# Start of the second sweep: engine choice for splitting the right operands, timing of the left sums, and which batches use split words

A Trainium2 kernel in Tile, reviewed for correctness before it was run.

## The reference

~~~python
import numpy as np
import jax
import jax.numpy as jnp
def _softmax(x, axis=-1):
    return jax.nn.softmax(x, axis=axis)
def _gelu(x):
    return jax.nn.gelu(x, approximate=True)
def _silu(x):
    return jax.nn.silu(x)
def _sigmoid(x):
    return jax.nn.sigmoid(x)
def _layernorm(x, axis=-1, eps=1e-5):
    m = jnp.mean(x, axis=axis, keepdims=True)
    v = jnp.var(x, axis=axis, keepdims=True)
    return (x - m) / jnp.sqrt(v + eps)
def _scatter_add(tgt, idx, src, axis=0):
    return tgt.at[idx].add(src)
def _segment_sum(src, seg, n):
    return jax.ops.segment_sum(src, seg, n)
kernel_name = 'mk_adj_preln_d1_adj_768_5037e4'
def setup_inputs(seed: int = 0):
    np.random.seed(seed)
    _w = jnp.asarray
    def _rec_inputs():
        import jax
        import jax.numpy as jnp
        _gk = jax.random.key(seed)
        x = -0.001003 + 1 * jax.random.normal(jax.random.fold_in(_gk, 1), (64, 256, 768), jnp.float32)
        _a = jax.random.bernoulli(jax.random.fold_in(_gk, 2), 0.015625, (64, 256, 256))
        adj = _a.astype(jnp.int32)
        return x, adj
    x, adj = _rec_inputs()
    def _L0_gnn_setup():
        import jax, jax.numpy as jnp
        import numpy as np
        B, L, H = (8, 256, 768)
        R = 128
        NUM_REL = 80
        NUM_BASE = NUM_REL // 2
        key = jax.random.key(seed)
        ks = jax.random.split(key, 12)
        s = 0.02
        E = jax.random.normal(ks[3], (NUM_REL, R), jnp.float32) * s
        E = E.at[0].set(0.0)
        return {'hidden_states': jax.random.normal(ks[0], (B, L, H), jnp.float32), 'heads': jax.random.randint(ks[1], (B, L, L), 0, 2), 'rels': jax.random.randint(ks[2], (B, L, L), 0, NUM_BASE), 'E': E, 'Wadj': jax.random.normal(ks[4], (H, H), jnp.float32) * s, 'badj': jnp.zeros((H,), jnp.float32), 'Wrev': jax.random.normal(ks[5], (H, H), jnp.float32) * s, 'brev': jnp.zeros((H,), jnp.float32), 'Wself': jax.random.normal(ks[6], (H, H), jnp.float32) * s, 'bself': jnp.zeros((H,), jnp.float32), 'Wr': jax.random.normal(ks[7], (H, R), jnp.float32) * s, 'br': jnp.zeros((H,), jnp.float32), 'Wrr': jax.random.normal(ks[8], (H, R), jnp.float32) * s, 'brr': jnp.zeros((H,), jnp.float32)}
    _L0_gnn_all = _L0_gnn_setup()
    _L0_gnn_in = {k: v for k, v in _L0_gnn_all.items() if k in ('E', 'Wadj', 'badj', 'Wrev', 'brev', 'Wself', 'bself', 'Wr', 'br', 'Wrr', 'brr', )}
    del _L0_gnn_all
    return {
        "x": x,
        "adj": adj,
        "L0_gnn_E": _L0_gnn_in["E"],
        "L0_gnn_Wadj": _L0_gnn_in["Wadj"],
        "L0_gnn_badj": _L0_gnn_in["badj"],
        "L0_gnn_Wrev": _L0_gnn_in["Wrev"],
        "L0_gnn_brev": _L0_gnn_in["brev"],
        "L0_gnn_Wself": _L0_gnn_in["Wself"],
        "L0_gnn_bself": _L0_gnn_in["bself"],
        "L0_gnn_Wr": _L0_gnn_in["Wr"],
        "L0_gnn_br": _L0_gnn_in["br"],
        "L0_gnn_Wrr": _L0_gnn_in["Wrr"],
        "L0_gnn_brr": _L0_gnn_in["brr"],
    }
def reference(x, adj, L0_gnn_E, L0_gnn_Wadj, L0_gnn_badj, L0_gnn_Wrev, L0_gnn_brev, L0_gnn_Wself, L0_gnn_bself, L0_gnn_Wr, L0_gnn_br, L0_gnn_Wrr, L0_gnn_brr):
    import jax
    import jax.numpy as jnp
    def _L0_gnn_ref(hidden_states, heads, rels, E, Wadj, badj, Wrev, brev, Wself, bself, Wr, br, Wrr, brr):
        import jax, jax.numpy as jnp
        import numpy as np
        B, L, H = (8, 256, 768)
        R = 128
        NUM_REL = 80
        NUM_BASE = NUM_REL // 2
        hs = hidden_states
        adj = heads.astype(hs.dtype)
        radj = jnp.swapaxes(adj, 1, 2)
        deg = adj.sum(-1)
        rdeg = radj.sum(-1)
        deg_c = jnp.where(deg > 0, deg, 1.0)
        rdeg_c = jnp.where(rdeg > 0, rdeg, 1.0)
        ctx = jnp.matmul(adj, hs @ Wadj.T + badj) / deg_c[..., None]
        ctx = ctx + jnp.matmul(radj, hs @ Wrev.T + brev) / rdeg_c[..., None]
        ctx = ctx + hs @ Wself.T + bself
        agg = jnp.einsum('bij,bijr->bir', adj, E[rels])
        rel = agg @ Wr.T + br * deg[..., None]
        rr = jnp.swapaxes(rels, 1, 2) + NUM_BASE
        rr = jnp.where(rr > NUM_BASE, rr, 0)
        ragg = jnp.einsum('bij,bijr->bir', radj, E[rr])
        rel = rel + ragg @ Wrr.T + brr * rdeg[..., None]
        return ctx + rel
    h = jnp.maximum(_layernorm(x, axis=-1), 0.0)
    x = x + _L0_gnn_ref(h, adj, adj, L0_gnn_E, L0_gnn_Wadj, L0_gnn_badj, L0_gnn_Wrev, L0_gnn_brev, L0_gnn_Wself, L0_gnn_bself, L0_gnn_Wr, L0_gnn_br, L0_gnn_Wrr, L0_gnn_brr)
    return x
~~~

## The kernel before

This version passed the check below.

~~~python
from contextlib import ExitStack
import concourse.bass as bass
import concourse.tile as tile
from concourse import mybir
from concourse.bass import ts
from concourse.masks import make_identity
from concourse._compat import with_exitstack
F32 = mybir.dt.float32
F32R = mybir.dt.float32r
BF16 = mybir.dt.bfloat16
I32 = mybir.dt.int32
AF = mybir.ActivationFunctionType
ALU = mybir.AluOpType
AX = mybir.AxisListType
P = 128
EPS = 1e-5
NMEAN, RSTD, RDEG, RRDEG = 8, 9, 10, 11
FIRST = -4096
STEP = 4096.0
PRODUCTS = {
    5: ("b0+b1", "+10"),
    7: ("a1+a2", "+22"),
    9: ("a0+a2", "+20"),
    15: ("b1+b2", "+11"),
    10: ("b2-a1", "+22 -11"),
    11: ("a1", "-12 +22 +10"),
    2: ("a2+b2", "+21 -01 -22"),
    3: ("a1+b1", "+12 -02 -11"),
    8: ("a1+b0+b1", "+02 -10"),
    6: ("a0+a2+b2", "+01 -20"),
    4: ("b2", "+21 -11 -20"),
    14: ("a0+a1+b0+b1", "-02"),
    12: ("a0+a2+b0+b2", "-01"),
    13: ("a0", "-00 +20 +02"),
    1: ("b0", "-00 +10 +01"),
}
LEFT1 = {
    "b0+b1": ("b0", ALU.add, "b1", "t0"),
    "b2-a1": ("b2", ALU.subtract, "a1", "t1"),
    "a1+b1": ("a1", ALU.add, "b1", "t2"),
    "a1+b0+b1": ("a1+b1", ALU.add, "b0", "b0"),
    "a0+a1+b0+b1": ("a0", ALU.add, "a1+b0+b1", "b1"),
    "a2+b2": ("a2", ALU.add, "b2", "a2"),
}
LEFT2 = {
    "a0+a2": ("a0", ALU.add, "a2", "a0"),
    "a1+a2": ("a1", ALU.add, "a2", "a1"),
    "a0+a2+b2": ("a0+a2", ALU.add, "b2", "a2"),
    "b1+b2": ("b1", ALU.add, "b2", "b1"),
    "a0+a2+b0+b2": ("b0", ALU.add, "a0+a2+b2", "a0+a2"),
}
ROWS = ((0, 1, None), (1, 2, None), (0, None, 2), (0, 2, 0), (1, None, 1), (1, 1, 0))
ORDER1 = (
    (5, "y", None, ((1, 1, 0),)),
    (10, "z", None, ((1, 1, 2),)),
    (8, "y", None, ((1, 1, 2),)),
    (11, "w", None, ((-1, 0, 2),)),
    (14, "y", 2, ((-1, 0, 2),)),
    (3, "w", 1, ((1, 1, 2),)),
    (13, "y", 3, ((-1, 0, 0),)),
    (2, "z", 0, ((1, 0, 1),)),
)
ORDER2 = (
    (7, "v", None, None),
    (9, "x", None, ((1, 0, 0),)),
    (15, "u", None, None),
    (7, "v", None, ((1, 0, 1, 2),)),
    (6, "x", None, ((1, 0, 1),)),
    (15, "u", None, ((1, 1, 1, 2),)),
    (4, "t", None, None),
    (12, "x", 4, ((-1, 1, 1),)),
    (4, "t", None, ((-1, 0, 1), (1, 1, 1))),
    (9, "x", None, None),
    (1, "x", 5, ((-1, 1, 0),)),
)
WORDS = {9: (5, 10), 7: (8, 11), 15: (14, 3), 4: (13, 2)}
LEFT_WORDS = (("x", "t0"), ("a", "a", "t1"), ("adj", "row", "t2"))
@with_exitstack
def kernel_body(
    ctx: ExitStack,
    tc: tile.TileContext,
    x: bass.AP,
    x_t: bass.AP,
    adj: bass.AP,
    e_t: bass.AP,
    wadj_t: bass.AP,
    wrev_t: bass.AP,
    wself_t: bass.AP,
    wr_t: bass.AP,
    wrr_t: bass.AP,
    bias: bass.AP,
    out: bass.AP,
):
    nc = tc.nc
    B, L, H = x.shape
    NREL = e_t.shape[1]
    NBASE = NREL // 2
    C = L // P
    F = H // P
    HO = H // 2
    NB = H // 3
    NROW = 5
    x_v = x.rearrange("b (c p) d -> b p c d", p=P)
    xt_v = x_t.rearrange("b (f p) i -> b p f i", p=P)
    adj_v = adj.rearrange("b (c p) s j -> b p c s j", p=P)
    out_v = out.rearrange("b (c p) d -> b p c d", p=P)
    const = ctx.enter_context(tc.tile_pool(name="const", bufs=1))
    ident = const.tile([P, P], F32, name="ident")
    make_identity(nc, ident)
    ones = const.tile([P, 1], F32, name="ones")
    nc.vector.memset(ones, 1.0)
    half = const.tile([P, C], F32, name="half")
    nc.vector.memset(half, -0.5)
    others = const.tile([P, B], F32, name="others")
    flag = const.tile([1, 1], I32, name="flag")
    def main_path(main: ExitStack):
        pool1 = main.enter_context(tc.tile_pool(name="pool1", bufs=1))
        pool2 = main.enter_context(tc.tile_pool(name="pool2", bufs=2))
        pool3 = main.enter_context(tc.tile_pool(name="pool3", bufs=3))
        dram = main.enter_context(tc.tile_pool(name="dram", bufs=3, space=bass.MemoryType.DRAM))
        kept = main.enter_context(tc.tile_pool(name="kept", bufs=1, space=bass.MemoryType.DRAM))
        ps3 = main.enter_context(tc.tile_pool(name="ps3", bufs=3, space=bass.MemoryType.PSUM))
        ps2 = main.enter_context(tc.tile_pool(name="ps2", bufs=2, space=bass.MemoryType.PSUM))
        ps1 = main.enter_context(tc.tile_pool(name="ps1", bufs=1, space=bass.MemoryType.PSUM))
        W = {n: pool1.tile([P, F, NB], F32, name=f"w{n}") for n in PRODUCTS}
        rows = pool1.tile([P, len(ROWS), NB], F32R, name="rows")
        hilo = pool1.tile([P, 2, C, H], F32R, tag="hilo", name="hilo")
        xT = pool1.tile([P, F, L], F32, tag="xT", name="xT")
        tok = [pool1.tile([P, C, NROW], F32, name=f"tok{i}") for i in range(2)]
        cols = [pool1.tile([P, C, 64], F32, name=f"cols{i}") for i in range(2)]
        def load_weights(products):
            for n in products:
                right = PRODUCTS[n][1]
                k, o = int(right[1]), int(right[2])
                v = (wadj_t, wrev_t, wself_t)[k].rearrange("(f p) o -> p f o", p=P)
                nc.sync.dma_start(W[n], v[:, :, ts(o, NB)])
        single = {right[1:]: n for n, (_, right) in PRODUCTS.items() if len(right) == 3}
        turned = set()
        def turn(n):
            if PRODUCTS[n][1][0] == "-" and n not in turned:
                nc.scalar.activation(W[n], W[n], AF.Copy, scale=-1.0)
                turned.add(n)
        def combine_weights(n, eng):
            first, *others = PRODUCTS[n][1].split()
            if not others:
                turn(n)
            for k, other in enumerate(others):
                m = single[other[1:]]
                turn(m)
                if other[0] == PRODUCTS[m][1][0]:
                    if first[0] == "-" and k == 0:
                        eng.tensor_tensor(W[n], W[m], W[n], op=ALU.subtract)
                    else:
                        eng.tensor_tensor(W[n], W[n], W[m], op=ALU.add)
                else:
                    assert first[0] == "+" or k > 0
                    eng.tensor_tensor(W[n], W[n], W[m], op=ALU.subtract)
        R = {}
        def load_rows():
            sizes = {"full": len(ROWS) * NB, "brow": H, "pick": 2 * P, "eT": NREL}
            work = pool2.tile([P, sum(sizes.values())], F32, tag="X", name="rows_work")
            wr = pool2.tile([P, 2, H], F32, tag="Xs", name="rows_wr")
            at = 0
            for n, size in sizes.items():
                R[n] = work[:, at : at + size]
                at += size
            for k in range(2):
                R[f"wr{k}"] = wr[:, k, :]
            nc.gpsimd.memset(work[:, : at - NREL], 0.0)
            R["full"] = R["full"].rearrange("p (k n) -> p k n", n=NB)
            R["pick"] = R["pick"].rearrange("p (k n) -> p k n", n=P)
            brow = R["brow"]
            nc.sync.dma_start(R["eT"], e_t)
            nc.sync.dma_start(R["wr0"], wr_t)
            nc.sync.dma_start(R["wr1"], wrr_t)
            for q in range(4):
                nc.sync.dma_start(brow[q * 32 : q * 32 + NROW, :], bias)
        def prepare_rows():
            eT, brow, pick = (R[n] for n in ("eT", "brow", "pick"))
            wr = R["wr0"], R["wr1"]
            for k, at in ((0, 1), (1, NBASE + 1)):
                to = pick[:, k, :].rearrange("p (q r) -> p q r", q=4)[:, :, 3 + k]
                nc.scalar.activation(to, eT[:, at : at + 1].to_broadcast([P, 4]), AF.Copy)
            for n in range(2):
                pr = ps2.tile([P, 512], F32, tag="pa", name=f"pr{n}")
                for k in range(2):
                    nc.tensor.matmul(pr[:, :HO], pick[:, k, :], wr[k][:, ts(n, HO)], start=(k == 0), stop=(k == 1))
                nc.vector.tensor_add(brow[:, ts(n, HO)], brow[:, ts(n, HO)], pr[:, :HO])
        def place_rows():
            brow, full = R["brow"], R["full"]
            hi = W[1].bitcast(F32R)
            for c in range(C):
                at = slice(c * 64, (c + 1) * 64)
                for k, (of, plus, minus) in enumerate(ROWS):
                    if of == c and minus is None:
                        nc.scalar.activation(full[at, k, :], brow[at, ts(plus, NB)], AF.Copy)
                    elif of == c and plus is None:
                        nc.scalar.activation(full[at, k, :], brow[at, ts(minus, NB)], AF.Copy, scale=-1.0)
                    elif of == c:
                        nc.gpsimd.tensor_tensor(
                            full[at, k, :], brow[at, ts(plus, NB)], brow[at, ts(minus, NB)], op=ALU.subtract
                        )
            nc.scalar.activation(hi, full, AF.Copy)
            nc.gpsimd.tensor_tensor(rows, full, hi.bitcast(F32), op=ALU.subtract)
            for q in (0, 2):
                at = slice(q * 32, (q + 1) * 32)
                nc.scalar.activation(rows[at], hi[at].bitcast(F32), AF.Copy)
        S = [{} for _ in range(B)]
        def load_x(b):
            s = S[b]
            s["x"] = pool1.tile([P, C, H], F32, tag="x", name=f"x_{b}")
            nc.sync.dma_start(s["x"], x_v[b])
        def load_adj(b):
            s = S[b]
            s["adj"] = pool1.tile([P, C, 2, L], I32, tag="adj", name=f"adj_{b}")
            nc.sync.dma_start(s["adj"], adj_v[b])
        def load_xt(b):
            s = S[b]
            nc.sync.dma_start(xT, xt_v[b])
        def load_sums(b, sweep):
            s = S[b]
            s["o"] = pool2.tile([P, C, H], F32, tag="o", name=f"o{sweep}_{b}")
            nc.sync.dma_start(s["o"], x_v[b] if sweep == 1 else s["sums"])
        def store_sums(b, c, sweep):
            s = S[b]
            if sweep == 1 and "sums" not in s:
                s["sums"] = kept.tile([P, C, H], F32, name=f"sums_{b}")
            to = s["sums"] if sweep == 1 else out_v[b]
            nc.sync.dma_start(to[:, c, :], s["o"][:, c, :])
        def degrees(b):
            s = S[b]
            t = tok[b % 2]
            s["a"] = pool2.tile([P, C, 2, L], F32R, tag="a", name=f"a_{b}")
            s["squares"] = pool2.tile([P, C], F32, tag="squares", name=f"squares_{b}")
            for c in range(C):
                for k in range(2):
                    nc.scalar.activation(s["a"][:, c, k, :], s["adj"][:, c, k, :], AF.Copy, accum_out=t[:, c, 4 - k : 5 - k])
                junk = pool1.tile([P, L], BF16, tag="junk", name=f"junk_{b}_{c}")
                nc.scalar.activation(junk, s["adj"][:, c, 1, :], AF.Square, accum_out=s["squares"][:, c : c + 1])
        def statistics(b):
            s = S[b]
            t, v = tok[b % 2], cols[b % 2]
            stats = pool2.tile([P, C, 2, 6], F32, tag="stats", name=f"stats_{b}")
            for c in range(C):
                for n in range(2):
                    nc.vector.bn_stats(stats[:, c, n, :], s["x"][:, c, ts(n, HO)])
                nc.vector.bn_aggr(v[:, c, NMEAN : RSTD + 1], stats[:, c, :, :])
            nc.vector.tensor_scalar(v[:, :, RSTD], v[:, :, RSTD], EPS, None, op0=ALU.add)
            nc.gpsimd.tensor_tensor(v[:, :, RSTD], v[:, :, RSTD], half, op=ALU.pow)
            nc.vector.tensor_scalar(v[:, :, NMEAN], v[:, :, NMEAN], -1.0, None, op0=ALU.mult)
            rest = pool2.tile([P, C], F32, tag="rest", name=f"rest_{b}")
            nc.vector.scalar_tensor_tensor(
                rest, s["squares"], 1.0, t[:, :, 3], op0=ALU.mult, op1=ALU.subtract, accum_out=others[:, b : b + 1]
            )
            nc.vector.tensor_scalar(t[:, :, 0:2], t[:, :, 3:5], 0.0, None, op0=ALU.is_gt)
            nc.vector.tensor_scalar(v[:, :, RDEG : RRDEG + 1], t[:, :, 3:5], 1.0, None, op0=ALU.max)
            nc.vector.reciprocal(v[:, :, RDEG : RRDEG + 1], v[:, :, RDEG : RRDEG + 1])
            to = v.rearrange("p c (k r) -> p c k r", k=2)[:, :, :, :NROW]
            nc.vector.tensor_copy(to, t.unsqueeze(2).to_broadcast([P, C, 2, NROW]))
        def spread(b):
            s = S[b]
            v = cols[b % 2]
            pt = ps1.tile([P, P], F32, tag="pt", name=f"pt_{b}")
            nc.tensor.transpose(pt, v.rearrange("p c k -> p (c k)"), ident)
            line = pool2.tile([P, P], F32, tag="line", name=f"line_{b}")
            nc.scalar.activation(line, pt, AF.Copy)
            s["tokT"] = pool3.tile([P, P], F32R, tag="tokT", name=f"tokT_{b}")
            nc.scalar.activation(s["tokT"], line, AF.Copy)
            d = dram.tile([4, C, P], F32, tag="d", name=f"d_{b}")
            for c in range(C):
                nc.sync.dma_start(d[:, c, :], line[c * 64 + NMEAN : c * 64 + RRDEG + 1, :])
            s["row"] = pool1.tile([P, 4, L], F32, tag="row", name=f"row_{b}")
            nc.sync.dma_start(
                s["row"].rearrange("p k i -> p (k i)"), d.rearrange("k c p -> (k c p)").partition_broadcast(P)
            )
            s["line"] = kept.tile([P, P], F32, name=f"kept_line_{b}")
            nc.sync.dma_start(s["line"], line)
        def normalise(b, c, last):
            s = S[b]
            v = cols[b % 2]
            rstd = v[:, c, RSTD : RSTD + 1]
            hx, hi, lo = (v[:, c, :] for v in (s["x"], hilo[:, 0], hilo[:, 1]))
            if last:
                nc.vector.scalar_tensor_tensor(lo, hx, rstd, hi.bitcast(F32), op0=ALU.mult, op1=ALU.subtract)
            else:
                nc.scalar.activation(hx, hx, AF.Relu, bias=v[:, c, NMEAN : NMEAN + 1])
                nc.scalar.activation(hi, hx, AF.Copy, scale=rstd)
        def new_left(b, sweep):
            s = S[b]
            third = sweep == 2 and b % 3 == 0 and b > 0
            s["X"] = (pool1 if third else pool2).tile(
                [P, F, 2, L], F32, tag="hilo" if third else "X", name=f"X{sweep}_{b}"
            )
            s["Xs"] = (pool1 if third else pool2).tile([P, F, L], F32, tag="xT" if third else "Xs", name=f"Xs{sweep}_{b}")
            s["L"] = {f"{'ab'[c]}{k}": s["X"][:, :, k, ts(c, P)] for c in range(C) for k in range(2)}
            s["L"] |= {f"{'ab'[c]}2": s["Xs"][:, :, ts(c, P)] for c in range(C)}
        def store_left(b):
            s = S[b]
            for n, many in (("X", 2), ("Xs", 1)):
                s["kept_" + n] = kept.tile([P, F, many, L], F32, name=f"kept_{n}_{b}")
                nc.scalar.dma_start(s["kept_" + n], s[n] if many > 1 else s[n].unsqueeze(2))
        def self_features(b):
            s = S[b]
            row = s["row"]
            parts = ((nc.gpsimd, 0, F),) if b > 0 else ((nc.gpsimd, 0, F // 2), (nc.vector, F // 2, F))
            for eng, f0, f1 in parts:
                for k, op in ((0, ALU.add), (1, ALU.mult)):
                    v = xT[:, f0:f1, :]
                    eng.tensor_tensor(v, v, row[:, k : k + 1, :].to_broadcast([P, f1 - f0, L]), op=op)
            nc.scalar.activation(s["Xs"], xT, AF.Relu)
        def aggregate(b, f):
            s = S[b]
            pa = ps2.tile([P, 512], F32, tag="pa", name=f"pa_{b}_{f}")
            k = 0
            for c in range(C):
                for part in range(2):
                    nc.tensor.matmul(
                        pa, hilo[:, part, c, ts(f, P)], s["a"][:, c, :, :].rearrange("p s i -> p (s i)"),
                        start=(k == 0), stop=(k == 2 * C - 1),
                    )
                    k += 1
            nc.vector.tensor_mul(
                s["X"][:, f, :, :].rearrange("p s i -> p (s i)"), pa, s["row"][:, 2:4, :].rearrange("p s i -> p (s i)")
            )
        def combine_left(b, name, eng=None):
            L = S[b]["L"]
            x, op, y, home = {**LEFT1, **LEFT2}[name]
            if home in L:
                L[name] = L[home]
            else:
                L[name] = pool1.tile([P, F, P], F32, tag=home, name=f"{name}_{b}")
            (eng or nc.gpsimd).tensor_tensor(L[name], L[x], L[y], op=op)
        left_words, right_words = {}, {}
        def split_left(b, n):
            value = S[b]["L"][PRODUCTS[n][0]]
            words = []
            for tag in LEFT_WORDS[len(left_words) % 3]:
                many = 2 if tag == "x" else 1
                pool = pool2 if tag == "a" else pool1
                t = pool.tile([P, many, F, P], F32R, tag=tag, name=f"words{len(words)}_{n}_{b}")
                words += [t[:, k] for k in range(many)]
            top = pool2.tile([P, F, P], F32, tag="top", name=f"top{n}_{b}")
            nc.vector.tensor_scalar(top.bitcast(I32), value.bitcast(I32), FIRST, None, op0=ALU.bitwise_and)
            nc.scalar.activation(words[0], top, AF.Copy)
            nc.vector.tensor_tensor(words[1], value, top, op=ALU.subtract)
            nc.vector.scalar_tensor_tensor(words[2], words[1].bitcast(F32), -STEP, top, op0=ALU.mult, op1=ALU.add)
            left_words[b, n] = words
        def split_right(n):
            work = pool1.tile([P, 2, F, NB], F32, tag="hilo", name=f"work{n}")
            top, rest = work[:, 0], work[:, 1]
            nc.vector.tensor_scalar(top.bitcast(I32), W[n].bitcast(I32), FIRST, None, op0=ALU.bitwise_and)
            nc.gpsimd.tensor_tensor(rest, W[n], top, op=ALU.subtract)
            first, others, diff = (
                pool1.tile([P, F, NB], F32R, tag=f"w{m}", name=f"w{n}_{k}")
                for k, m in enumerate((WORDS[n][0], n, WORDS[n][1]))
            )
            nc.scalar.activation(first, top, AF.Copy)
            nc.scalar.activation(others, rest, AF.Copy, scale=STEP)
            nc.vector.scalar_tensor_tensor(diff, top, -1.0 / STEP, rest, op0=ALU.mult, op1=ALU.add)
            right_words[n] = first, others, diff
        def product_first(b, n, ps):
            l, r = left_words[b, n], right_words[n]
            for k in range(2):
                for f in range(F):
                    nc.tensor.matmul(
                        ps, l[k][:, f, :], r[k][:, f, :], start=(k == 0 and f == 0), stop=(k == 1 and f == F - 1)
                    )
            nc.scalar.activation(ps, ps, AF.Copy, scale=1.0 + 1.0 / STEP)
        def product(b, n, ps, start, row=None):
            words = (b, n) in left_words
            if words:
                l, r, start = left_words[b, n][2], right_words[n][2], False
            else:
                l, r = S[b]["L"][PRODUCTS[n][0]], W[n]
            for f in range(F):
                nc.tensor.matmul(
                    ps, l[:, f, :], r[:, f, :], start=(start and f == 0), stop=(row is None and f == F - 1),
                    skip_group_check=not start,
                )
            if row is not None:
                nc.tensor.matmul(ps, S[b]["tokT"], rows[:, row, :], start=False, stop=True, skip_group_check=not start)
        def add_out(b, ps, sign, c, n, many=1):
            o = S[b]["o"][:, c, n * NB : (n + many) * NB]
            if many > 1:
                o = o.rearrange("p (k n) -> p k n", k=many)
                ps = ps.unsqueeze(1).to_broadcast([P, many, NB])
            if sign > 0:
                nc.vector.tensor_add(o, o, ps)
            else:
                nc.vector.tensor_sub(o, o, ps)
        def multiply(b, n, bank, row, reads, sweep):
            banks = S[b].setdefault(f"banks{sweep}", {})
            if reads is None and (b, n) not in left_words:
                return
            start = bank not in banks
            if start:
                pool, tag = (ps1, "xy"[b % 2] if bank == "x" else bank) if bank in ("x", "y") else (ps3, "q")
                banks[bank] = pool.tile([P, 512], F32, tag=tag, name=f"{bank}{sweep}_{b}")[:, :NB]
            if reads is None:
                product_first(b, n, banks[bank])
                return
            product(b, n, banks[bank], start, row)
            for read in reads:
                add_out(b, banks[bank], *read)
        def flag_others():
            total = pool1.tile([P, 1], F32, name="total")
            nc.vector.tensor_reduce(total, others, AX.X, ALU.add)
            pf = ps1.tile([P, P], F32, tag="pt", name="pf")
            nc.tensor.matmul(pf[:1, :1], total, ones[:, :1], start=True, stop=True)
            nc.vector.tensor_scalar(flag, pf[:1, :1], 1.0, None, op0=ALU.min)
        def start():
            load_x(0)
            load_adj(0)
            load_xt(0)
            load_weights((5,))
            degrees(0)
            statistics(0)
            spread(0)
            load_rows()
            load_weights((10, 15, 8))
            load_adj(1)
            load_sums(0, 1)
            for c in range(C):
                normalise(0, c, False)
                normalise(0, c, True)
            load_x(1)
            load_weights((7, 11, 14, 3, 13, 9, 2, 12))
            new_left(0, 1)
            self_features(0)
            for f in range(F):
                aggregate(0, f)
            prepare_rows()
            load_xt(1)
            store_left(0)
            degrees(1)
            load_adj(2)
            combine_left(0, "b0+b1")
            combine_left(0, "b2-a1", nc.vector)
            combine_left(0, "a1+b1")
            combine_left(0, "a1+b0+b1")
            combine_weights(10, nc.vector)
        def first_step(k):
            if k == 0:
                turn(14)
            if k < len(ORDER1) - 2 and ORDER1[k + 2][0] != 14:
                combine_weights(ORDER1[k + 2][0], nc.vector)
            if k == 1:
                statistics(1)
            if k == 2:
                place_rows()
                spread(1)
            if k == 3:
                for c in range(C):
                    normalise(1, c, False)
                    normalise(1, c, True)
                load_x(2)
        def others_of_step(M, A, N, k):
            if A is not None:
                if k == 0:
                    new_left(A, 1)
                    self_features(A)
                for f in ((0, 1), (2, 3), (4,), (5,))[k] if 0 <= k < 4 else ():
                    aggregate(A, f)
                if k == 3:
                    store_left(A)
            if N is not None:
                if k == 0:
                    degrees(N)
                if k == 1:
                    statistics(N)
                    load_xt(N)
                if k == 2 and N + 1 < B:
                    load_adj(N + 1)
                if k == 3:
                    spread(N)
                if k == 4:
                    for c in range(C):
                        normalise(N, c, False)
                if k in (5, 6):
                    normalise(N, k - 5, True)
                if k == 6 and N + 1 < B:
                    load_x(N + 1)
        def step1(t):
            M, A, N = t, t + 1, t + 2
            A, N = (b if b < B else None for b in (A, N))
            wait = {0: 4, 1: 2}.get(t, 0)
            if A is not None:
                load_sums(A, 1)
            for k, product_of in enumerate(ORDER1):
                if t == 0:
                    first_step(k)
                if k == 2:
                    combine_left(M, "a0+a1+b0+b1")
                if k == 3:
                    combine_left(M, "a2+b2")
                multiply(M, *product_of, 1)
                for at in range(k, k + 1 if k + 1 < len(ORDER1) else k + 1 + wait):
                    others_of_step(M, A, N, at - wait)
                if t == B - 1 and k == 2:
                    flag_others()
                    load_sums(0, 2)
                    front2(0)
                if k == 5:
                    store_sums(M, 1, 1)
            if t == 1:
                for n in (12, 6, 4, 1):
                    combine_weights(n, nc.vector)
            if A is not None:
                for name in ("b0+b1", "b2-a1", "a1+b1", "a1+b0+b1"):
                    combine_left(A, name)
            store_sums(M, 0, 1)
        def front2(b):
            s = S[b]
            new_left(b, 2)
            nc.scalar.dma_start(s["X"], s["kept_X"])
            nc.scalar.dma_start(s["Xs"], s["kept_Xs"][:, :, 0, :])
            line = pool2.tile([P, P], F32, tag="line", name=f"line2_{b}")
            nc.sync.dma_start(line, s["line"])
            s["line2"] = line
        def step2(t):
            M, A = t, t + 1
            s = S[M]
            if A < B:
                load_sums(A, 2)
            if M > 0 and M + 2 < B:
                front2(M + 2)
            if M == 0:
                front2(1)
            s["tokT"] = pool3.tile([P, P], F32R, tag="tokT", name=f"tokT2_{M}")
            nc.scalar.activation(s["tokT"], s["line2"], AF.Copy)
            for k, (n, *how) in enumerate(ORDER2):
                b = A if (n, how[-1]) == (9, None) else M
                if k == (2 if M == 0 else 0):
                    combine_left(M, "a0+a2+b0+b2")
                if k == 0 and A < B:
                    ahead2(A)
                if b < B:
                    multiply(b, n, *how, 2)
                if M == 0 and n in WORDS and how[-1] is not None:
                    split_right(n)
                if k == 1 and M > 0:
                    split_left(M, 4)
                if A < B and k in (3, 5, 8):
                    split_left(A, {3: 9, 5: 7, 8: 15}[k])
                if how[-1] and n == 4:
                    store_sums(M, 0, 2)
            store_sums(M, 1, 2)
            if M == 0 and B > 2:
                front2(2)
        def ahead2(b):
            for name in ("a0+a2", "a1+a2", "a0+a2+b2", "b1+b2"):
                combine_left(b, name)
        nc.scalar.activation(half[:, :1], half[:, :1], AF.Copy)
        for i in range(2):
            nc.vector.memset(tok[i], 1.0)
            nc.vector.memset(cols[i], 0.0)
        start()
        for t in range(B):
            step1(t)
            if t == 0:
                load_weights((6, 4, 1))
        ahead2(0)
        for t in range(B):
            step2(t)
    def general_path(sub: ExitStack):
        pool1 = sub.enter_context(tc.tile_pool(name="g1", bufs=1))
        psum = sub.enter_context(tc.tile_pool(name="gp", bufs=2, space=bass.MemoryType.PSUM))
        w_sb = [pool1.tile([P, F, H], F32, name=f"g_w{i}") for i in range(3)]
        for t, src in zip(w_sb, (wadj_t, wrev_t, wself_t)):
            nc.sync.dma_start(t, src.rearrange("(f p) o -> p f o", p=P))
        brow = pool1.tile([NROW, H], F32, name="g_brow")
        nc.sync.dma_start(brow, bias)
        eT = pool1.tile([P, NREL], F32, name="g_eT")
        nc.sync.dma_start(eT, e_t)
        wide = pool1.tile([P, P], F32, name="g_ones")
        nc.vector.memset(wide, 1.0)
        ew = pool1.tile([NREL, 2, H], F32, name="g_ew")
        for s, src in enumerate((wr_t, wrr_t)):
            w = pool1.tile([P, H], F32, name=f"g_wr{s}")
            nc.sync.dma_start(w, src)
            for n in range(2):
                pe = psum.tile([P, 512], F32, tag="po", name=f"g_pe{s}{n}")
                nc.tensor.matmul(pe[:NREL, :HO], eT, w[:, ts(n, HO)], start=True, stop=True)
                nc.vector.tensor_copy(ew[:, s, ts(n, HO)], pe[:NREL, :HO])
        with tc.For_i(0, B, 1) as b:
            x_sb = pool1.tile([P, C, H], F32, name="g_x")
            nc.sync.dma_start(x_sb, x_v[b])
            adj_sb = pool1.tile([P, C, 2, L], I32, name="g_adj")
            nc.sync.dma_start(adj_sb, adj_v[b])
            val = pool1.tile([P, C, 2, L], F32, name="g_val")
            nc.vector.tensor_copy(val, adj_sb)
            stats = pool1.tile([P, C, 2, 6], F32, name="g_stats")
            mv = pool1.tile([P, C, 2], F32, name="g_mv")
            h = pool1.tile([P, C, H], F32, name="g_h")
            for c in range(C):
                for n in range(2):
                    nc.vector.bn_stats(stats[:, c, n, :], x_sb[:, c, ts(n, HO)])
                nc.vector.bn_aggr(mv[:, c, :], stats[:, c, :, :])
            nc.vector.tensor_scalar(mv[:, :, 1], mv[:, :, 1], EPS, None, op0=ALU.add)
            nc.gpsimd.tensor_tensor(mv[:, :, 1], mv[:, :, 1], half, op=ALU.pow)
            for c in range(C):
                nc.vector.tensor_scalar(
                    h[:, c, :], x_sb[:, c, :], mv[:, c, 0:1], 0.0, op0=ALU.subtract, op1=ALU.max
                )
                nc.vector.tensor_scalar(h[:, c, :], h[:, c, :], mv[:, c, 1:2], None, op0=ALU.mult)
            tok = pool1.tile([P, C, NROW], F32, name="g_tok")
            nc.vector.memset(tok, 1.0)
            for k in range(2):
                nc.vector.tensor_reduce(tok[:, :, 4 - k], val[:, :, k, :], AX.X, ALU.add)
            nc.vector.tensor_scalar(tok[:, :, 0:2], tok[:, :, 3:5], 0.0, None, op0=ALU.is_gt)
            nc.vector.scalar_tensor_tensor(
                tok[:, :, 0:2], tok[:, :, 3:5], 0.0, tok[:, :, 0:2], op0=ALU.min, op1=ALU.add
            )
            tokT = pool1.tile([NROW, L], F32, name="g_tokT")
            for c in range(C):
                pt = psum.tile([P, 512], F32, tag="pt", name=f"g_pt{c}")
                nc.tensor.transpose(pt[:NROW, :P], tok[:, c, :], ident)
                nc.vector.tensor_copy(tokT[:, ts(c, P)], pt[:NROW, :P])
            pd = psum.tile([P, 512], F32, tag="pt", name="g_pd")
            for c in range(C):
                nc.tensor.matmul(
                    pd, wide, val[:, c].rearrange("p s i -> p (s i)"), start=(c == 0), stop=(c == C - 1)
                )
            rdeg = pool1.tile([P, 2 * L], F32, name="g_rdeg")
            nc.vector.tensor_scalar(rdeg, pd, 0.0, None, op0=ALU.is_le)
            nc.vector.scalar_tensor_tensor(rdeg, pd, 0.0, rdeg, op0=ALU.max, op1=ALU.add)
            nc.vector.reciprocal(rdeg, rdeg)
            left = pool1.tile([P, F, 3, L], F32, name="g_left")
            for f in range(F):
                pa = psum.tile([P, 512], F32, tag="pt", name=f"g_pa{f}")
                for c in range(C):
                    nc.tensor.matmul(
                        pa, h[:, c, ts(f, P)], val[:, c].rearrange("p s i -> p (s i)"),
                        start=(c == 0), stop=(c == C - 1),
                    )
                nc.vector.tensor_mul(left[:, f, 0:2, :].rearrange("p s i -> p (s i)"), pa, rdeg)
                ph = psum.tile([P, 512], F32, tag="po", name=f"g_ph{f}")
                for c in range(C):
                    nc.tensor.transpose(ph[:, ts(c, P)], h[:, c, ts(f, P)], ident)
                nc.vector.tensor_copy(left[:, f, 2, :], ph[:, :L])
            junk = pool1.tile([P, L], F32, name="g_junk")
            idx = pool1.tile([P, C, 2, L], F32, name="g_idx")
            for c in range(C):
                fwd, ifwd = val[:, c, 1, :], idx[:, c, 1, :]
                rev, irev = val[:, c, 0, :], idx[:, c, 0, :]
                nc.vector.tensor_scalar(ifwd, fwd, 0.0, float(NREL), op0=ALU.is_lt, op1=ALU.mult)
                nc.vector.tensor_add(ifwd, ifwd, fwd)
                nc.vector.tensor_scalar(ifwd, ifwd, 0.0, float(NREL - 1), op0=ALU.max, op1=ALU.min)
                nc.vector.tensor_scalar(irev, rev, float(NBASE), float(NREL - 1), op0=ALU.add, op1=ALU.min)
                nc.vector.scalar_tensor_tensor(irev, rev, 0.0, irev, op0=ALU.is_gt, op1=ALU.mult)
            sums = pool1.tile([P, NREL], F32, name="g_sums")
            sumsT = pool1.tile([NREL, 2, L], F32, name="g_sumsT")
            for s in range(2):
                for c in range(C):
                    for k in range(NREL):
                        nc.vector.scalar_tensor_tensor(
                            junk, idx[:, c, 1 - s, :], float(k), val[:, c, 1 - s, :], op0=ALU.is_equal, op1=ALU.mult,
                            accum_out=sums[:, k : k + 1],
                        )
                    ps = psum.tile([P, 512], F32, tag="pt", name=f"g_ps{s}{c}")
                    nc.tensor.transpose(ps[:NREL, :P], sums, ident)
                    nc.vector.tensor_copy(sumsT[:, s, ts(c, P)], ps[:NREL, :P])
            for c in range(C):
                for n in range(2):
                    terms = [(tokT[:, ts(c, P)], brow)]
                    terms += [(sumsT[:, s, ts(c, P)], ew[:, s, :]) for s in range(2)]
                    terms += [(left[:, f, s, ts(c, P)], w_sb[s][:, f, :]) for f in range(F) for s in range(3)]
                    po = psum.tile([P, 512], F32, tag="po", name=f"g_po{c}{n}")
                    for k, (lhsT, w) in enumerate(terms):
                        nc.tensor.matmul(
                            po[:, :HO], lhsT, w[:, ts(n, HO)], start=(k == 0), stop=(k == len(terms) - 1)
                        )
                    o = x_sb[:, c, ts(n, HO)]
                    nc.vector.tensor_add(o, po[:, :HO], o)
            nc.sync.dma_start(out_v[b], x_sb)
    with ExitStack() as main:
        with tc.manual_schedule():
            main_path(main)
    any_other = nc.values_load(flag[0:1, 0:1])
    with tc.If(any_other > 0), ExitStack() as sub:
        general_path(sub)
_PRE = "L0_gnn_"
_TRANSPOSED = ("E", "Wadj", "Wrev", "Wself", "Wr", "Wrr")
_ROWS = ("badj", "brev", "bself", "br", "brr")
def kernel(**inputs):
    import numpy as _np
    import concourse.bacc as _bacc
    import concourse.tile as _tile
    from concourse import mybir as _mybir
    from concourse.bass_utils import run_bass_kernel_spmd as _run
    x, adj = _np.asarray(inputs["x"]), _np.asarray(inputs["adj"])
    given = {
        "x": x,
        "x_t": x.transpose(0, 2, 1),
        "adj": _np.stack([adj.transpose(0, 2, 1), adj], axis=2),
        **{n: _np.asarray(inputs[_PRE + n]).T for n in _TRANSPOSED},
        "bias": _np.stack([_np.asarray(inputs[_PRE + n]) for n in _ROWS]),
    }
    nc = _bacc.Bacc("TRN2", target_bir_lowering=False, num_devices=1)
    arrays, args = {}, []
    for name, a in given.items():
        a = _np.ascontiguousarray(a)
        arrays[f"in_{name}_dram"] = a
        args.append(nc.dram_tensor(f"in_{name}_dram", a.shape, _mybir.dt.from_np(a.dtype), kind="ExternalInput").ap())
    args.append(nc.dram_tensor("out_0_dram", x.shape, _mybir.dt.float32, kind="ExternalOutput").ap())
    with _tile.TileContext(nc) as tc:
        kernel_body(tc, *args)
    r = _run(nc, [arrays], core_ids=[0])
    return r.results[0]["out_0_dram"]
~~~

## The change

The change relieves the start of sweep 2, where splitting the right operands, forming the left sums of batch 1 and splitting its left operands all crowd into step 0. `split_right` now takes an engine, GpSimd for the first two products and VectorE for the later two, and `ahead2(1)` moves to k = 5. Batch 1 is multiplied in plain fp32 like batch 0, so its `split_left` work disappears. The three-word products start with batch 2.

~~~diff
--- before.py
+++ after.py
@@ -344,13 +344,13 @@
             nc.scalar.activation(words[0], top, AF.Copy)
             nc.vector.tensor_tensor(words[1], value, top, op=ALU.subtract)
             nc.vector.scalar_tensor_tensor(words[2], words[1].bitcast(F32), -STEP, top, op0=ALU.mult, op1=ALU.add)
             left_words[b, n] = words
-        def split_right(n):
+        def split_right(n, eng):
             work = pool1.tile([P, 2, F, NB], F32, tag="hilo", name=f"work{n}")
             top, rest = work[:, 0], work[:, 1]
             nc.vector.tensor_scalar(top.bitcast(I32), W[n].bitcast(I32), FIRST, None, op0=ALU.bitwise_and)
-            nc.gpsimd.tensor_tensor(rest, W[n], top, op=ALU.subtract)
+            eng.tensor_tensor(rest, W[n], top, op=ALU.subtract)
             first, others, diff = (
                 pool1.tile([P, F, NB], F32R, tag=f"w{m}", name=f"w{n}_{k}")
                 for k, m in enumerate((WORDS[n][0], n, WORDS[n][1]))
             )
@@ -531,17 +531,17 @@
             for k, (n, *how) in enumerate(ORDER2):
                 b = A if (n, how[-1]) == (9, None) else M
                 if k == (2 if M == 0 else 0):
                     combine_left(M, "a0+a2+b0+b2")
-                if k == 0 and A < B:
+                if k == (5 if M == 0 else 0) and A < B:
                     ahead2(A)
                 if b < B:
                     multiply(b, n, *how, 2)
                 if M == 0 and n in WORDS and how[-1] is not None:
-                    split_right(n)
-                if k == 1 and M > 0:
+                    split_right(n, nc.gpsimd if k < 5 else nc.vector)
+                if k == 1 and M > 1:
                     split_left(M, 4)
-                if A < B and k in (3, 5, 8):
+                if 1 < A < B and k in (3, 5, 8):
                     split_left(A, {3: 9, 5: 7, 8: 15}[k])
                 if how[-1] and n == 4:
                     store_sums(M, 0, 2)
             store_sums(M, 1, 2)
~~~

## The check

The check is the build for the chip, then a run in the instruction-level simulator with its race detector on. The run must end, and the outputs must be finite and agree with the reference within bounds. The ways it can end:

A. it passes
B. a data race: two accesses to the same memory (SBUF, PSUM or DRAM) that nothing orders, a PSUM bank conflict among them
C. a semaphore race: a wait that different increments can meet, or an increment or clear that is not ordered with a wait and can change what the wait sees
D. deadlock or hang: instructions wait on each other for ever, whether the build finds the cycle, the simulator stops, or the run times out
E. NaN or inf turns up in an output or on the way
F. wrong values: finite, but they differ from the reference by more than the check allows
G. a read of memory that was never written or still holds another tile's data, or an access out of bounds
H. the build refuses the kernel: no space, an operand or instruction that the hardware rules do not allow, or a check of the builder such as low-precision accumulation
I. the chip stops the program with an error

## The review, before the run

**Which batches have words.** `left_words` is filled only by `split_left`. The new guards are `if k == 1 and M > 1` and `if 1 < A < B and k in (3, 5, 8)`. Batch 1 is A at M = 0 and M at M = 1, so none of (1, 9), (1, 7), (1, 15), (1, 4) is ever entered. The entries with `reads is None` return early for it, including `(9, "x", None, None)` at k = 9 of step 0. Its main products take `l, r = S[b]["L"][PRODUCTS[n][0]], W[n]`.

**Who owns W[n] by then.** `split_right` still runs in step 0, under `if M == 0 and n in WORDS and how[-1] is not None`, at k = 1, 3, 5, 8 for n = 9, 7, 15, 4. It allocates `first, others, diff` under tags `w{m}` with m = WORDS[n][0], n, WORDS[n][1]. The middle one, `others`, has the tag of `W[n]` itself, in `pool1` with bufs=1. Before the change the last reader of `W[9]` was inside `split_right(9)`, so the slot came free. Now `product(1, 9)`, a whole step later, still reads `W[9]`, and likewise 7, 15 and 4.

**Order, worked out for n = 9.**
- ACT: `activation(others, rest, ...)` needs slot w9, which is held until PE has run `product(1, 9)` in step 1.
- DVE: at k = 3, `split_right(7)` writes `top` in a new `work` tile, tag "hilo", bufs=1. That needs work9 released, and so needs ACT's read of `rest` into `others`.
- DVE: `add_out` for product 6 (k = 4) stands behind that `top` write.
- PE: product 12 of batch 0 (k = 7) writes the x bank again and must follow that `add_out`. `product(1, 9)` comes later still.

The main path is under `tc.manual_schedule()`, and the hand-interleaved code indicates that written order is kept. The ring is then closed: ACT → PE → DVE → ACT. A second ring runs through GpSimd: `rest` of n = 7 waits for `top`, and `ahead2(1)`, now at k = 5, stands behind it, yet `product(1, 9)` needs its "a0+a2". The slot demand has no solution in written order, and the build should report it.

**If ready work could pass the blocked work.** `others` could then wait for batch 1, since its first reader is `product_first(2, 9)` at k = 9 of step 1. A second fault would remain. `if k == (2 if M == 0 else 0)` forms "a0+a2+b0+b2" at k = 0 for M = 1, and its home in LEFT2 is "a0+a2", in place. `product(1, 9)` at k = 1 then reads the overwritten sum. Split batches are immune because their words were taken earlier; batch 0 is immune because it waits until k = 2. Batch 1 would be finite and wrong.

**Checked and found safe.**
- `eng.tensor_tensor(rest, W[n], top, ...)` on VectorE: all SBUF, same start partition, same fp32 subtract.
- `ahead2(1)` at k = 5 of step 0: its old consumers in that step, the `split_left(1, ...)` calls, are gone. Batch 0's "a0+a2+b0+b2" at k = 2 uses another tile.
- `first` and `diff` slots (w5, w10, w8, w11, w14, w3, w13, w2): those weights were last used in sweep 1.
- PSUM for batch 1: skipped first products allocate no bank, so `start` is True at the first real product.
- `LEFT_WORDS[len(left_words) % 3]` still rotates consistently from batch 2.
- Numerics: plain fp32 for batch 1 would be fine, as it is for batch 0.
- The general path and the flag are untouched.

**Least trust:** `others` under tag `w{n}` in `split_right`, while batch 1 still reads `W[n]`.

Chances: A 2%, B 2%, C 1%, D 72%, E 1%, F 12%, G 7%, H 3%, I 0%.

Forecast: D

## The result

The version deadlocked.

~~~text
DeadlockException: Deadlock detected!
Tile w9_1_11231 (needed by I-11234, InstActivation from kernel.py::358) is waiting for a slot of tag 'w9' of pool 'pool1' (bufs=1); all of that tag's slots are held by w9_95.
Tile work7_11245 (needed by I-11246, InstTensorScalarPtr from kernel.py::351) is waiting for a slot of tag 'hilo' of pool 'pool1' (bufs=1); all of that tag's slots are held by work9_11227.
If the tiles on a line above must be live at the same time, raise bufs= for their tag or give some of them another tag.
  line 706, in kernel: with _tile.TileContext(nc) as tc:
~~~

## The repair

A later version passed the same check. Against the failing version:

~~~diff
--- before.py
+++ after.py
@@ -345,31 +345,32 @@
             nc.vector.tensor_tensor(words[1], value, top, op=ALU.subtract)
             nc.vector.scalar_tensor_tensor(words[2], words[1].bitcast(F32), -STEP, top, op0=ALU.mult, op1=ALU.add)
             left_words[b, n] = words
-        def split_right(n, eng):
-            work = pool1.tile([P, 2, F, NB], F32, tag="hilo", name=f"work{n}")
+        def split_right(n, k):
+            work = pool1.tile([P, 2, F, NB], F32, tag="hilo", name=f"work{n}_{k}")
             top, rest = work[:, 0], work[:, 1]
-            nc.vector.tensor_scalar(top.bitcast(I32), W[n].bitcast(I32), FIRST, None, op0=ALU.bitwise_and)
-            eng.tensor_tensor(rest, W[n], top, op=ALU.subtract)
-            first, others, diff = (
-                pool1.tile([P, F, NB], F32R, tag=f"w{m}", name=f"w{n}_{k}")
-                for k, m in enumerate((WORDS[n][0], n, WORDS[n][1]))
-            )
-            nc.scalar.activation(first, top, AF.Copy)
-            nc.scalar.activation(others, rest, AF.Copy, scale=STEP)
-            nc.vector.scalar_tensor_tensor(diff, top, -1.0 / STEP, rest, op0=ALU.mult, op1=ALU.add)
-            right_words[n] = first, others, diff
+            names = [(f"w{m}", f"w{n}_{i}") for i, m in enumerate((*WORDS[n], n))]
+            tiles = [pool1.tile([P, F, NB], F32R, tag=t, name=m) for t, m in (names[:2] if k == 0 else names[2:])]
+            right_words.setdefault(n, []).extend(tiles)
+            if k == 0:
+                nc.vector.tensor_scalar(top.bitcast(I32), W[n].bitcast(I32), FIRST, None, op0=ALU.bitwise_and)
+                nc.scalar.activation(tiles[0], top, AF.Copy)
+            nc.vector.tensor_tensor(rest, W[n], top if k == 0 else right_words[n][0].bitcast(F32), op=ALU.subtract)
+            if k == 0:
+                nc.vector.scalar_tensor_tensor(tiles[1], top, -1.0 / STEP, rest, op0=ALU.mult, op1=ALU.add)
+            else:
+                nc.scalar.activation(tiles[0], rest, AF.Copy, scale=STEP)
         def product_first(b, n, ps):
             l, r = left_words[b, n], right_words[n]
             for k in range(2):
                 for f in range(F):
                     nc.tensor.matmul(
-                        ps, l[k][:, f, :], r[k][:, f, :], start=(k == 0 and f == 0), stop=(k == 1 and f == F - 1)
+                        ps, l[k][:, f, :], r[2 * k][:, f, :], start=(k == 0 and f == 0), stop=(k == 1 and f == F - 1)
                     )
             nc.scalar.activation(ps, ps, AF.Copy, scale=1.0 + 1.0 / STEP)
         def product(b, n, ps, start, row=None):
             words = (b, n) in left_words
             if words:
-                l, r, start = left_words[b, n][2], right_words[n][2], False
+                l, r, start = left_words[b, n][2], right_words[n][1], False
             else:
                 l, r = S[b]["L"][PRODUCTS[n][0]], W[n]
             for f in range(F):
@@ -522,7 +523,7 @@
             s = S[M]
             if A < B:
                 load_sums(A, 2)
-            if M > 0 and M + 2 < B:
+            if M > 1 and M + 2 < B:
                 front2(M + 2)
             if M == 0:
                 front2(1)
@@ -530,14 +531,14 @@
             nc.scalar.activation(s["tokT"], s["line2"], AF.Copy)
             for k, (n, *how) in enumerate(ORDER2):
                 b = A if (n, how[-1]) == (9, None) else M
-                if k == (2 if M == 0 else 0):
+                if k == (2 if M < 2 else 0):
                     combine_left(M, "a0+a2+b0+b2")
-                if k == (5 if M == 0 else 0) and A < B:
+                if k == (3 if M == 0 else 0) and A < B:
                     ahead2(A)
                 if b < B:
                     multiply(b, n, *how, 2)
-                if M == 0 and n in WORDS and how[-1] is not None:
-                    split_right(n, nc.gpsimd if k < 5 else nc.vector)
+                if M < 2 and n in WORDS and how[-1] is not None:
+                    split_right(n, M)
                 if k == 1 and M > 1:
                     split_left(M, 4)
                 if 1 < A < B and k in (3, 5, 8):
@@ -545,8 +546,8 @@
                 if how[-1] and n == 4:
                     store_sums(M, 0, 2)
             store_sums(M, 1, 2)
-            if M == 0 and B > 2:
-                front2(2)
+            if M < 2 and M + 2 < B:
+                front2(M + 2)
         def ahead2(b):
             for name in ("a0+a2", "a1+a2", "a0+a2+b2", "b1+b2"):
                 combine_left(b, name)
~~~

## Which parts matter

Each of these was run through the same check:

- the repair without its part at lines 366 to 366 (from `ps, l[k][:, f, :], r[k][:, f, :], start=(k == 0 and f == 0), stop=(k =`) of the failing version: passed the check
- the repair without its part at lines 525 to 525 (from `if M > 0 and M + 2 < B:`) of the failing version: passed the check
- only the part of the repair at lines 348 to 360 (from `def split_right(n, eng):`) of the failing version: was refused by the build ("IndexError: list index out of range /   line 565, in main_path: step2(t) /   line 539, in step2: multiply(b, n, *how, 2)")
- the repair without its part at lines 372 to 372 (from `l, r, start = left_words[b, n][2], right_words[n][2], False`) of the failing version: gave wrong values ("output 0 (64, 256, 768): relative error 2.939e-01 (under 2e-2 is asked for); farthest at (28, 125, 314): -0.9001330137252808 for 1.654254674911499")
- the repair without its part at lines 533 to 535 (from `if k == (2 if M == 0 else 0):`) of the failing version: gave wrong values ("output 0 (64, 256, 768): relative error 4.910e-02 (under 2e-2 is asked for); farthest at (1, 172, 130): -1.9796473979949951 for 0.24865210056304932")
- the repair without its part at lines 539 to 549 (from `if M == 0 and n in WORDS and how[-1] is not None:`) of the failing version: was refused by the build ("IndexError: list index out of range /   line 565, in main_path: step2(t) /   line 539, in step2: multiply(b, n, *how, 2)")

## Why

**The fault.** The guards `if k == 1 and M > 1` and `if 1 < A < B and k in (3, 5, 8)` take batch 1 out of `left_words`. Its products then fall to `l, r = S[b]["L"][PRODUCTS[n][0]], W[n]`, and that read happens in step 1. `split_right` still runs in step 0 and still places `others` under tag `w{n}`, the one slot that `W[n]` itself holds. Before the change no batch after 0 read `W[n]` for a split n, so the slot was free once `split_right` had read it.

**Code order for n = 9.**
1. Step 0, k = 1: `split_right(9)` allocates work9 and reaches `nc.scalar.activation(others, rest, AF.Copy, scale=STEP)`.
2. Step 0, k = 3: `split_right(7)` writes `top` in work7.
3. Step 0, k = 5: `ahead2(1)` forms batch 1's "a0+a2" on GpSimd.
4. Step 1, k = 1: `product(1, 9)` reads `W[9]`.

**Who waits for whom.** The first waiter is at 1 and its holder's last reader is at 4. That is the message's first line: `w9_1` is the tile numbered 1 in `name=f"w{n}_{k}"`, which is `others`, and w9_95 is `W[9]`. The activation is also a reader of work9, so work9 stays held and work7, tag "hilo" with bufs=1, cannot start. That is the second line.

Item 4 cannot run to free them. "a0+a2" stands behind the GpSimd subtract for `rest` of n = 7, which needs `top` of work7. On the other engines, `add_out` of product 6 stands behind that `top` on VectorE, and product 12 needs the x bank read first. Both rings close only if engines keep written order. The tool prints the two slot waits, not these links.

**What the repair does.** `split_right(n, k)` now has two phases. With k = 0 it makes only `first` and `diff`, under the tags of weights finished in sweep 1, and leaves `W[n]` alone. With k = 1 it writes `others` under `w{n}`, called through `if M < 2 and n in WORDS and how[-1] is not None` after batch 1's own product. The holder's last reader then precedes the waiter. This is a cure, not a silencing. The two IndexError runs show only that the function and its call must change together: an engine passed as `k` gives one tile.

**The other parts.**
- Line 372 follows from the new list order. Without it `product` takes `others` for `diff`: error 2.939e-01.
- Line 366 follows from the same order, yet the check passes without it. `diff` then stands in for `others`, which loses about STEP × (left rest) × (right rest). Each rest is below 2^-11 of its value, so that is under 2^-10 of a term, by arithmetic. The line is right but too small in effect for the 2e-2 bound.
- Lines 533 to 535 cure a second fault. With `2 if M == 0 else 0`, batch 1 overwrites "a0+a2" in place at k = 0, before `product(1, 9)` at k = 1. The run without this part errs by 4.910e-02, farthest in batch 1.
- Line 525 is not needed for the check. Without it `front2(3)` is called at both ends of step 1, and the later call's tiles are the ones read.

**Not settled (not run).** Whether the move to VectorE for `rest`, or `ahead2` at k = 3 instead of 5, matters alone; whether the change to `front2` at the end of the step is needed; and whether restoring the old guards for batch 1 in the failing version passes once `ahead2(1)` is back at k = 0 (left at k = 5, `split_left(1, 9)` at k = 3 would look up an "a0+a2" that is not yet formed).

## On a chip

No program reaches the chip, because the deadlock over slots is found when the kernel is built. The second fault is not a matter of the checker: the code overwrites "a0+a2" before batch 1 reads it, and the run without lines 533 to 535 gave wrong values, so a chip executing those instructions should give them too (not run there).

## The review in hindsight

The review was right in letter and cause. The step that decided it was asking who owns `W[n]` once batch 1 is no longer split: "The middle one, `others`, has the tag of `W[n]` itself", set against "`product(1, 9)`, a whole step later, still reads `W[9]`". It then predicted both waits that the tool printed, `others` on w9 and work7 on "hilo".

It also found the second fault, the in-place "a0+a2+b0+b2" at k = 0 for M = 1, and said that it would be finite and wrong. The run without lines 533 to 535 bears that out, with its farthest error in batch 1.

The closing of the ring rested on written order being kept under `tc.manual_schedule()`, which the review marked as indicated rather than shown. The result agrees with it.

## What to carry to other kernels

When a change moves a batch from a prepared copy back to the original operand, list every later write that reuses the original's slot, and check that it comes after the new last reader in code order. With bufs=1, a writer placed before that reader can close a ring through any engine queue on which the reader's inputs stand behind the blocked work. Check in-place results in the same way: a home that was safe while words were taken early may be overwritten too soon once the plain sum is read. A loose bound can also pass a wrong operand, as the run without line 366 did, so check split-word algebra on paper.
